# A change to a kernel

A Trainium2 kernel in raw Bass for eight cores. Each change is traced through the code before it is run; then its result is given, and at the end why.

## The inputs

From the reference program:

~~~python
kernel_name = 'mk_seq_postln_d1_jaxref_1024_752de4'
def setup_inputs(seed: int = 0):
    np.random.seed(seed)
    _w = jnp.asarray
    def _L0_attn_setup():
        import jax, jax.numpy as jnp
        import numpy as np
        D_MODEL = 1024
        B, S = (4, 4096)
        def _linear_scan(x_scan, a):
            def combine(l, r):
                al, xl = l
                ar, xr = r
                return (al * ar, ar * xl + xr)
            _, h = jax.lax.associative_scan(combine, (a, x_scan), axis=1)
            return h
        key = jax.random.key(seed)
        ks = jax.random.split(key, 4)
        scale = 1.0 / np.sqrt(D_MODEL)
        return {'x': jax.random.normal(ks[0], (B, S, D_MODEL), dtype=jnp.float32), 'Wg': jax.random.normal(ks[1], (D_MODEL, D_MODEL), dtype=jnp.float32) * scale, 'bg': jnp.zeros((D_MODEL,), dtype=jnp.float32), 'Wv': jax.random.normal(ks[2], (D_MODEL, D_MODEL), dtype=jnp.float32) * scale, 'bv': jnp.zeros((D_MODEL,), dtype=jnp.float32), 'Wd': jax.random.normal(ks[3], (D_MODEL, D_MODEL), dtype=jnp.float32) * scale, 'bd': jnp.ones((D_MODEL,), dtype=jnp.float32)}
    _L0_attn_in = _L0_attn_setup()
    def _L0_ffn_setup():
        import jax, jax.numpy as jnp
        import numpy as np
        DIM = 1024
        def _reference_tuple_inner(x, W_r, W_k, W_v, mu_r, mu_k):
            B, T, C = x.shape
            x_prev = jnp.concatenate([jnp.zeros((B, 1, C), x.dtype), x[:, :-1, :]], axis=1)
            xr = mu_r * x + (1.0 - mu_r) * x_prev
            xk = mu_k * x + (1.0 - mu_k) * x_prev
            r = jax.nn.sigmoid(jnp.einsum('btc,dc->btd', xr, W_r))
            k = jnp.einsum('btc,dc->btd', xk, W_k)
            k_act = jnp.square(jax.nn.relu(k))
            out = r * jnp.einsum('btc,dc->btd', k_act, W_v)
            new_state = x[:, -1, :]
            return (out, new_state)
        key = jax.random.key(seed)
        ks = jax.random.split(key, 6)
        B, T, C = (8, 2048, DIM)
        x = jax.random.normal(ks[0], (B, T, C), dtype=jnp.float32)
        s = 1.0 / np.sqrt(C)
        W_r = jax.random.uniform(ks[1], (C, C), jnp.float32, -s, s)
        W_k = jax.random.uniform(ks[2], (C, C), jnp.float32, -s, s)
        W_v = jax.random.uniform(ks[3], (C, C), jnp.float32, -s, s)
        mu_r = jax.random.uniform(ks[4], (C,), jnp.float32)
        mu_k = jax.random.uniform(ks[5], (C,), jnp.float32)
        return {'x': x, 'W_r': W_r, 'W_k': W_k, 'W_v': W_v, 'mu_r': mu_r, 'mu_k': mu_k}
    _L0_ffn_in = _L0_ffn_setup()
    _d = {
        "L0_attn_x": _L0_attn_in["x"],
        "L0_attn_Wg": _L0_attn_in["Wg"],
        "L0_attn_bg": _L0_attn_in["bg"],
        "L0_attn_Wv": _L0_attn_in["Wv"],
        "L0_attn_bv": _L0_attn_in["bv"],
        "L0_attn_Wd": _L0_attn_in["Wd"],
        "L0_attn_bd": _L0_attn_in["bd"],
        "L0_ffn_W_r": _L0_ffn_in["W_r"],
        "L0_ffn_W_k": _L0_ffn_in["W_k"],
        "L0_ffn_W_v": _L0_ffn_in["W_v"],
        "L0_ffn_mu_r": _L0_ffn_in["mu_r"],
        "L0_ffn_mu_k": _L0_ffn_in["mu_k"],
    }
    _x0 = _d["L0_attn_x"]
    _d["L0_attn_x"] = jax.random.normal(jax.random.fold_in(jax.random.key(seed), 1), (8, 4096, 1024), dtype=_x0.dtype)
    del _x0
    return _d
~~~

## The kernel

This version passes the check below.

~~~python
import contextlib
import numpy as np
import concourse.bass as bass
import concourse.mybir as mybir
from concourse.bass_utils import run_bass_kernel_spmd
F32 = mybir.dt.float32
BF16 = mybir.dt.bfloat16
AF = mybir.ActivationFunctionType
ALU = mybir.AluOpType
D = 1024
NB = 8
T = 8
N = 512
SEQ = T * N
EPS = 1e-5
UNITS = [(t, k) for k in range(NB) for t in (0, 1)] + [(t, k) for t in range(2, T) for k in range(NB)]
UIDX = {tk: u for u, tk in enumerate(UNITS)}
NU = len(UNITS)
NSLOT = NU + NB * T
END = NSLOT + 7
STAT_AT = {0: 17, 1: 22, 2: 27}
STAT_AT.update({t: 8 * t + 9 for t in range(3, T)})
STAT_AT.update({T + t: NU + 8 * t + 9 for t in range(T)})
Q_STATS = {s: q for q, s in STAT_AT.items()}
Q_FIRST = {s + 1: q for q, s in STAT_AT.items()}
Q_SECOND = {s + 2: q for q, s in STAT_AT.items()}
Q_THIRD = {s + 3: q for q, s in STAT_AT.items()}
Q_FOURTH = {s + 4: q for q, s in STAT_AT.items()}
SUM_AT = {}
SQ_AT = {}
for t in range(T):
    for k in range(4):
        free = {1: 18, 2: 23}.get(t, 0)
        SUM_AT.setdefault(max(free, UIDX[(t, 4 + k)] + 1), []).append((t, k))
        SQ_AT.setdefault(max(free, UIDX[(t, 2 * k + 1)] + 2), []).append((t, k))
        SUM_AT.setdefault(NU + 8 * t + 8, []).append((T + t, k))
        SQ_AT.setdefault(NU + 8 * t + (7, 8, 9, 9)[k], []).append((T + t, k))
MIX_AT = {}
for k in range(NB):
    MIX_AT.setdefault(NU - 8 + k, []).append((0, k))
for t in range(1, T):
    for k in range(NB):
        MIX_AT.setdefault(NU + 8 * (t - 1) + min(k, 6), []).append((t, k))
ZUSE = {0: (0, 1), 1: (1, 1), 2: (2, 1), 3: (0, 2), 4: (1, 2), 5: (0, 3), 6: (1, 3), 7: (0, 4)}
def build_nc():
    nc = bass.Bass("TRN2", target_bir_lowering=False)
    xt = nc.dram_tensor("xt", [T, 128, NB * N], F32, kind="ExternalInput").ap()
    wg_d = nc.dram_tensor("wg", [128, 8192], F32, kind="ExternalInput").ap()
    wv_d = nc.dram_tensor("wv", [128, 8192], F32, kind="ExternalInput").ap()
    wd_d = nc.dram_tensor("wd", [128, 8192], F32, kind="ExternalInput").ap()
    wr_d = nc.dram_tensor("wr", [128, 8192], F32, kind="ExternalInput").ap()
    wk_d = nc.dram_tensor("wk", [128, 8192], F32, kind="ExternalInput").ap()
    wo_d = nc.dram_tensor("wvf", [128, 8192], F32, kind="ExternalInput").ap()
    bpk_d = nc.dram_tensor("bpk", [128, 40], F32, kind="ExternalInput").ap()
    yt = nc.dram_tensor("yt", [T, 128, NB * N], F32, kind="ExternalOutput").ap()
    y1d = nc.dram_tensor("y1d", [128, NB * SEQ], F32, kind="Internal").ap()
    y1d3 = y1d.rearrange("p (k n) -> p k n", k=NB)
    es = contextlib.ExitStack()
    with es:
        def sb(name, shape, dt, stack=es):
            return stack.enter_context(nc.sbuf_tensor(name, shape, dt))
        wrb = sb("wrb", [128, 8192], BF16)
        wkb = sb("wkb", [128, 8192], BF16)
        wob = sb("wob", [128, 8192], BF16)
        z0 = sb("z0", [128, NB * (N + 1)], F32)
        z1 = sb("z1", [128, NB * (N + 1)], F32)
        xbf = [sb("xbf0", [128, NB * N], BF16), sb("xbf1", [128, NB * N], BF16)]
        xra = sb("xra", [128, NB * N], BF16)
        y1a = sb("y1a", [128, NB * (N + 1)], F32)
        dif = sb("dif", [128, 2 * N], F32)
        zs = sb("zs", [128, 4 * N], BF16)
        zq = sb("zq", [128, NB * N], BF16)
        var = sb("var", [128, N], F32)
        bpk = sb("bpk_s", [128, 40], F32)
        ones = sb("ones", [128, 128], BF16)
        carry = sb("carry", [128, NB], F32)
        eps = sb("eps", [128, 1], F32)
        part_a = contextlib.ExitStack()
        wgb = sb("wgb", [128, 8192], BF16, part_a)
        wvb = sb("wvb", [128, 8192], BF16, part_a)
        wdb = sb("wdb", [128, 8192], BF16, part_a)
        xres = sb("xres", [128, 4 * N], F32, part_a)
        sg = sb("sg", [128, 3 * N], F32, part_a)
        aa = sb("aa", [128, 3 * N], F32, part_a)
        part_a.close()
        rb = [sb("r0", [128, NB * N], F32), sb("r1", [128, NB * N], F32)]
        kab = [sb("kab0", [128, NB * N], BF16), sb("kab1", [128, NB * N], BF16)]
        xrb = sb("xrb", [128, NB * N], BF16)
        rl = sb("rl", [128, 2 * N], F32)
        bank = [es.enter_context(nc.psum_tensor(f"b{i}", [128, N], F32)) for i in range(6)]
        psm = es.enter_context(nc.psum_tensor("psm", [128, N], F32))
        psq = es.enter_context(nc.psum_tensor("psq", [128, N], F32))
        def sem(name):
            return es.enter_context(nc.semaphore(name))
        s_const, s_bpk = sem("const"), sem("bpk_in")
        s_wa = [sem(f"wa{k}") for k in range(NB)]
        s_wr, s_wk, s_wo = sem("wr_in"), sem("wk_in"), sem("wo_in")
        s_xbf = [sem(f"xbf{i}_in") for i in range(3)]
        s_xres = [sem(f"xres{i}_in") for i in range(4)]
        s_st = [[sem(f"z{i}_out{h}") for h in range(2)] for i in range(3)]
        s_y1 = [sem(f"y1_{k}_in") for k in range(NB)]
        s_yo = [[sem(f"y{i}_out{h}") for h in range(2)] for i in range(2)]
        s_trio, s_grp, s_stat = sem("trio"), sem("grp"), sem("stat")
        s_sg, s_tv, s_sd = sem("sg_done"), sem("tv_done"), sem("sd_done")
        s_msq, s_rs, s_zq = sem("msq"), sem("rs"), sem("zq_done")
        s_rl, s_kab, s_r = sem("rl_done"), sem("kab_done"), sem("r_done")
        s_xs, s_scan, s_var, s_sub, s_app = sem("xs"), sem("scan"), sem("var_done"), sem("sub"), sem("app")
        s_dif, s_mix, s_om = sem("dif_done"), sem("mix"), sem("om")
        s_aff, s_car, s_z, s_zs, s_res = sem("aff"), sem("car"), sem("z_add"), sem("zs_done"), sem("res_add")
        block = es.enter_context(nc.Block())
        zx = wkb[:, :].bitcast(F32)
        y1buf = [y1a, z1]
        xk = [xbf[0], xbf[1]]
        xr = [xra, xrb]
        xin = [xbf[0], xbf[1], xra]
        def blk(t, k):
            return t[:, k * N:(k + 1) * N]
        def ring(t, i, n):
            return t[:, (i % n) * N:(i % n + 1) * N]
        def zcols(q, lo, hi):
            if q >= T:
                return rb[(q - T) % 2][:, lo * N:hi * N]
            if ZUSE[q][0] == 2:
                return zx[:, lo * N:hi * N]
            return (z0, z1)[ZUSE[q][0]][:, lo * N:hi * N]
        def z3(q, h):
            return zcols(q, 4 * h, 4 * h + 4).rearrange("p (k n) -> p k n", k=4)
        def y1now(t, k):
            return y1buf[t % 2][:, k * (N + 1) + 1:(k + 1) * (N + 1)]
        def y1prev(t, k):
            return y1buf[t % 2][:, k * (N + 1):k * (N + 1) + N]
        mean4 = bass.AP(psm, 0, [[N, 128], [0, 4], [1, N]])
        rstd4 = bass.AP(psq, 0, [[N, 128], [0, 4], [1, N]])
        def wt(w, k, kc):
            return w[:, (k * 8 + kc) * 128:(k * 8 + kc + 1) * 128]
        @block.sync
        def _(sp):
            sp.dma_start(out=bpk[:, :], in_=bpk_d).then_inc(s_bpk, 16)
            def load_res(u):
                t, k = UNITS[u]
                if u >= 4:
                    sp.wait_ge(s_z, u - 3)
                sp.dma_start(out=ring(xres, u, 4), in_=xt[t][:, k * N:(k + 1) * N]).then_inc(s_xres[u % 4], 16)
            def load_y1(t, k):
                b, n = ZUSE[t]
                sp.wait_ge(s_st[b][k // 4], 16 * n)
                if t == 0:
                    sp.wait_ge(s_const, 4)
                    sp.dma_start(out=y1now(0, k), in_=y1d3[:, k, 0:N]).then_inc(s_y1[k], 16)
                    return
                b, n = ZUSE[t - 1]
                sp.wait_ge(s_st[b][k // 4], 16 * n)
                if t == 1:
                    sp.wait_ge(s_st[1][0], 16 * ZUSE[6][1])
                    sp.wait_ge(s_st[1][1], 16 * ZUSE[6][1])
                else:
                    sp.wait_ge(s_res, 8 * (t - 2) + k + 1)
                sp.dma_start(out=y1buf[t % 2][:, k * (N + 1):(k + 1) * (N + 1)],
                             in_=y1d3[:, k, t * N - 1:(t + 1) * N]).then_inc(s_y1[k], 16)
            def store(q, h):
                sp.wait_ge(s_app, 2 * q + h + 1)
                if q < T:
                    sp.dma_start(out=y1d3[:, 4 * h:4 * h + 4, q * N:(q + 1) * N],
                                 in_=z3(q, h)).then_inc(s_st[ZUSE[q][0]][h], 16)
                else:
                    sp.dma_start(out=yt[q - T][:, 4 * h * N:(4 * h + 4) * N],
                                 in_=zcols(q, 4 * h, 4 * h + 4)).then_inc(s_yo[(q - T) % 2][h], 16)
            for u in range(3):
                load_res(u)
            for s in range(END):
                if s + 3 < NU:
                    load_res(s + 3)
                if s in Q_THIRD:
                    store(Q_THIRD[s], 0)
                if s in Q_FOURTH:
                    store(Q_FOURTH[s], 1)
                if s == 40:
                    for k in range(NB):
                        load_y1(0, k)
                if s == NU - 1:
                    for k in range(NB):
                        load_y1(1, k)
                if s >= NU and (s - NU) // 8 + 1 < T:
                    t, j = (s - NU) // 8 + 1, (s - NU) % 8
                    if t >= 2:
                        for k in ((0, 1, 2), (3, 4), (5, 6, 7))[j] if j < 3 else ():
                            load_y1(t, k)
            for i in range(2):
                for h in range(2):
                    sp.wait_ge(s_yo[i][h], 16 * (T // 2))
        @block.gpsimd
        def _(g):
            g.memset(ones[:, :], 1.0 / D).then_inc(s_const, 1)
            g.memset(carry[:, :], 0.0).then_inc(s_const, 1)
            g.memset(eps[:, :], EPS).then_inc(s_const, 1)
            g.memset(bass.AP(y1a, 0, [[NB * (N + 1), 128], [N + 1, NB]]), 0.0).then_inc(s_const, 1)
            def load_x(t, h):
                if t >= 3:
                    last = UIDX[(t - 3, NB - 1)]
                    g.wait_ge(s_trio, 3 * last + 3)
                g.dma_start(out=xin[t % 3][:, 4 * h * N:(4 * h + 4) * N],
                            in_=xt[t][:, 4 * h * N:(4 * h + 4) * N]).then_inc(s_xbf[t % 3], 16)
            def load_wa(k):
                cols = slice(k * 1024, (k + 1) * 1024)
                g.dma_start(out=wgb[:, cols], in_=wg_d[:, cols]).then_inc(s_wa[k], 16)
                g.dma_start(out=wvb[:, cols], in_=wv_d[:, cols]).then_inc(s_wa[k], 16)
                g.dma_start(out=wdb[:, cols], in_=wd_d[:, cols]).then_inc(s_wa[k], 16)
            load_x(0, 0)
            load_x(0, 1)
            load_wa(0)
            load_x(1, 0)
            load_x(1, 1)
            for k in range(1, NB):
                load_wa(k)
                if k == 4:
                    load_x(2, 0)
                    load_x(2, 1)
            def affine(u):
                g.wait_ge(s_sd, u + 1)
                g.tensor_scalar(out=ring(aa, u, 3), in0=ring(aa, u, 3), scalar1=0.998, scalar2=0.001,
                                op0=ALU.mult, op1=ALU.add).then_inc(s_aff, 1)
            def z_add(u):
                t, k = UNITS[u]
                g.wait_ge(s_scan, u + 1)
                zb = zcols(t, k, k + 1)
                g.tensor_copy(out=carry[:, k:k + 1], in_=zb[:, N - 1:N]).then_inc(s_car, 1)
                g.wait_ge(s_car, u + 1)
                g.wait_ge(s_xres[u % 4], 16 * (u // 4 + 1))
                g.tensor_tensor(out=zb, in0=zb, in1=ring(xres, u, 4), op=ALU.add).then_inc(s_z, 1)
            def pair_sum(q, k):
                if q < T:
                    g.wait_ge(s_z, UIDX[(q, 4 + k)] + 1)
                else:
                    g.wait_ge(s_res, 8 * (q - T) + 4 + k + 1)
                if q >= 1:
                    g.wait_ge(s_stat, q)
                g.tensor_tensor(out=blk(zs, k), in0=zcols(q, k, k + 1), in1=zcols(q, 4 + k, 5 + k),
                                op=ALU.add).then_inc(s_zs, 1)
            def res_add(t, k):
                g.wait_ge(s_om, 8 * t + k + 1)
                zb = blk(rb[t % 2], k)
                g.tensor_tensor(out=zb, in0=zb, in1=y1now(t, k), op=ALU.add).then_inc(s_res, 1)
            for s in range(END):
                if s < NU:
                    affine(s)
                if 1 <= s <= NU:
                    z_add(s - 1)
                if NU < s <= NSLOT:
                    t, j = (s - 1 - NU) // 8, (s - 1 - NU) % 8
                    for i in range(3 * j, 3 * j + 3):
                        if i >= 16:
                            res_add(t, i - 16)
                for q, k in SUM_AT.get(s, ()):
                    pair_sum(q, k)
                if s in (16, 17, 25, 33, 41):
                    t = {16: 3, 17: 4, 25: 5, 33: 6, 41: 7}[s]
                    load_x(t, 0)
                    load_x(t, 1)
                if s == 19:
                    for c in range(4):
                        cols = slice(c * 2048, (c + 1) * 2048)
                        g.dma_start(out=wrb[:, cols], in_=wr_d[:, cols]).then_inc(s_wr, 16)
                if s == 21:
                    for c in range(4):
                        cols = slice(c * 2048, (c + 1) * 2048)
                        g.dma_start(out=wob[:, cols], in_=wo_d[:, cols]).then_inc(s_wo, 16)
                if s == 35:
                    g.wait_ge(s_st[2][0], 16)
                    g.wait_ge(s_st[2][1], 16)
                    for c in range(4):
                        cols = slice(c * 2048, (c + 1) * 2048)
                        g.dma_start(out=wkb[:, cols], in_=wk_d[:, cols]).then_inc(s_wk, 16)
        @block.scalar
        def _(a):
            a.wait_ge(s_bpk, 16)
            a.wait_ge(s_const, 4)
            def evac(u):
                t, k = UNITS[u]
                b = 3 * (u % 2)
                if u >= 3:
                    a.wait_ge(s_scan, u - 2)
                a.wait_ge(s_trio, 3 * u + 1)
                a.activation(out=ring(sg, u, 3), in_=bank[b][:, :], func=AF.Sigmoid,
                             bias=bpk[:, k:k + 1]).then_inc(s_sg, 1)
                a.wait_ge(s_trio, 3 * u + 2)
                a.activation(out=bank[b + 1][:, :], in_=bank[b + 1][:, :], func=AF.Tanh,
                             bias=bpk[:, 8 + k:9 + k]).then_inc(s_tv, 1)
                a.wait_ge(s_trio, 3 * u + 3)
                a.activation(out=ring(aa, u, 3), in_=bank[b + 2][:, :], func=AF.Sigmoid,
                             bias=bpk[:, 16 + k:17 + k]).then_inc(s_sd, 1)
            def square(q, p):
                if q < T:
                    a.wait_ge(s_z, UIDX[(q, 2 * p + 1)] + 1)
                else:
                    a.wait_ge(s_res, 8 * (q - T) + 2 * p + 2)
                if q >= 1:
                    a.wait_ge(s_stat, q)
                a.activation(out=zq[:, 2 * p * N:(2 * p + 2) * N], in_=zcols(q, 2 * p, 2 * p + 2),
                             func=AF.Square).then_inc(s_zq, 1)
            def square_mean(q):
                a.wait_ge(s_stat, q + 1)
                a.activation(out=var[:, :], in_=psm[:, :], func=AF.Square).then_inc(s_msq, 1)
            def rstd(q):
                a.wait_ge(s_var, q + 1)
                a.activation(out=var[:, :], in_=var[:, :], func=AF.Ln, bias=eps[:, 0:1]).then_inc(s_msq, 1)
                a.wait_ge(s_msq, 2 * q + 2)
                a.activation(out=psq[:, :], in_=var[:, :], func=AF.Exp, scale=-0.5).then_inc(s_rs, 1)
            def relu(n):
                t, k = n // 8, n % 8
                gidx = 24 * t + k
                a.wait_ge(s_grp, gidx + 1)
                if n >= 2:
                    a.wait_ge(s_kab, n - 1)
                a.activation(out=ring(rl, n, 2), in_=bank[gidx % 6][:, :], func=AF.Relu).then_inc(s_rl, 1)
            def relu_square(n):
                t, k = n // 8, n % 8
                a.wait_ge(s_rl, n + 1)
                if t >= 2:
                    a.wait_ge(s_grp, 24 * (t - 2) + 24)
                a.activation(out=blk(kab[t % 2], k), in_=ring(rl, n, 2), func=AF.Square).then_inc(s_kab, 1)
            def gate(n):
                t, k = n // 8, n % 8
                gidx = 24 * t + 8 + k
                a.wait_ge(s_grp, gidx + 1)
                if t >= 2:
                    a.wait_ge(s_yo[t % 2][k // 4], 16 * (t // 2))
                a.activation(out=blk(rb[t % 2], k), in_=bank[gidx % 6][:, :], func=AF.Sigmoid).then_inc(s_r, 1)
            for s in range(END):
                if s in Q_FIRST:
                    square_mean(Q_FIRST[s])
                if s < NU:
                    evac(s)
                elif s < NSLOT:
                    t, j = (s - NU) // 8, (s - NU) % 8
                    for i in range(3 * j, 3 * j + 3):
                        if i < 8:
                            relu(8 * t + i)
                            if i >= 1:
                                relu_square(8 * t + i - 1)
                        elif i < 16:
                            if i == 8:
                                relu_square(8 * t + 7)
                            gate(8 * t + i - 8)
                for q, p in SQ_AT.get(s, ()):
                    square(q, p)
                if s in Q_FIRST:
                    rstd(Q_FIRST[s])
        @block.vector
        def _(v):
            v.wait_ge(s_bpk, 16)
            v.wait_ge(s_const, 4)
            def product(u):
                b = 3 * (u % 2)
                v.wait_ge(s_sg, u + 1)
                v.wait_ge(s_tv, u + 1)
                v.tensor_tensor(out=ring(sg, u, 3), in0=ring(sg, u, 3), in1=bank[b + 1][:, :],
                                op=ALU.mult).then_inc(s_xs, 1)
            def scan(u):
                t, k = UNITS[u]
                v.wait_ge(s_aff, u + 1)
                v.wait_ge(s_xs, u + 1)
                if t >= 1:
                    v.wait_ge(s_car, UIDX[(t - 1, k)] + 1)
                b, n = ZUSE[t]
                if n >= 2:
                    v.wait_ge(s_st[b][k // 4], 16 * (n - 1))
                v.tensor_tensor_scan(out=zcols(t, k, k + 1), data0=ring(aa, u, 3), data1=ring(sg, u, 3),
                                     initial=carry[:, k:k + 1], op0=ALU.mult, op1=ALU.add).then_inc(s_scan, 1)
            def variance(q):
                v.wait_ge(s_msq, 2 * q + 1)
                v.tensor_tensor(out=var[:, :], in0=psq[:, :], in1=var[:, :],
                                op=ALU.subtract).then_inc(s_var, 1)
            def centre(q, h):
                v.wait_ge(s_zs, 4 * q + 4)
                v.wait_ge(s_zq, 4 * q + 4)
                v.tensor_tensor(out=z3(q, h), in0=z3(q, h), in1=mean4, op=ALU.subtract).then_inc(s_sub, 1)
            def scale(q, h):
                v.wait_ge(s_rs, q + 1)
                v.wait_ge(s_sub, 2 * q + h + 1)
                v.tensor_tensor(out=z3(q, h), in0=z3(q, h), in1=rstd4, op=ALU.mult).then_inc(s_app, 1)
            def mix(t, k):
                n = 8 * t + k
                v.wait_ge(s_y1[k], 16 * (t + 1))
                v.tensor_tensor(out=ring(dif, n, 2), in0=y1now(t, k), in1=y1prev(t, k),
                                op=ALU.subtract).then_inc(s_dif, 1)
                v.wait_ge(s_dif, n + 1)
                if t < 2:
                    v.wait_ge(s_trio, 3 * UIDX[(6 + t, NB - 1)] + 3)
                else:
                    v.wait_ge(s_grp, 24 * (t - 2) + 8)
                v.scalar_tensor_tensor(out=blk(xk[t % 2], k), in0=ring(dif, n, 2), scalar=bpk[:, 32 + k:33 + k],
                                       in1=y1prev(t, k), op0=ALU.mult, op1=ALU.add).then_inc(s_mix, 1)
                if t == 1:
                    v.wait_ge(s_z, NU)
                elif t >= 2:
                    v.wait_ge(s_grp, 24 * (t - 2) + 16)
                v.scalar_tensor_tensor(out=blk(xr[t % 2], k), in0=ring(dif, n, 2), scalar=bpk[:, 24 + k:25 + k],
                                       in1=y1prev(t, k), op0=ALU.mult, op1=ALU.add).then_inc(s_mix, 1)
            def gated(t, k):
                gidx = 24 * t + 16 + k
                v.wait_ge(s_r, 8 * t + k + 1)
                v.wait_ge(s_grp, gidx + 1)
                zb = blk(rb[t % 2], k)
                v.tensor_tensor(out=zb, in0=zb, in1=bank[gidx % 6][:, :], op=ALU.mult).then_inc(s_om, 1)
            for s in range(END):
                if s in Q_FIRST:
                    variance(Q_FIRST[s])
                if s < NU:
                    product(s)
                    scan(s)
                elif s < NSLOT:
                    t, j = (s - NU) // 8, (s - NU) % 8
                    for i in range(3 * j, 3 * j + 3):
                        if i >= 16:
                            gated(t, i - 16)
                if s in Q_FIRST:
                    centre(Q_FIRST[s], 0)
                if s in Q_SECOND:
                    centre(Q_SECOND[s], 1)
                if s in Q_THIRD:
                    scale(Q_THIRD[s], 0)
                if s in Q_FOURTH:
                    scale(Q_FOURTH[s], 1)
                for t, k in MIX_AT.get(s, ()):
                    mix(t, k)
        @block.tensor
        def _(p):
            p.wait_ge(s_const, 4)
            def trio(u):
                t, k = UNITS[u]
                b = 3 * (u % 2)
                p.wait_ge(s_wa[k], 48)
                p.wait_ge(s_xbf[t % 3], 32 * (t // 3 + 1))
                for gi, (w, freed) in enumerate(((wgb, s_sg), (wvb, s_xs), (wdb, s_sd))):
                    if u >= 2:
                        p.wait_ge(freed, u - 1)
                    for kc in range(NB):
                        mm = p.matmul(out=bank[b + gi][:, :], lhsT=wt(w, k, kc), rhs=blk(xin[t % 3], kc),
                                      start=(kc == 0), stop=(kc == NB - 1))
                    mm.then_inc(s_trio, 1)
            def group(t, i):
                gidx = 24 * t + i
                kind, k = i // 8, i % 8
                old = gidx - 6
                if old < 0:
                    u = NU - 2 + gidx // 3
                    p.wait_ge((s_sg, s_xs, s_sd)[gidx % 3], u + 1)
                else:
                    p.wait_ge((s_rl, s_r, s_om)[old % 24 // 8], 8 * (old // 24) + old % 8 + 1)
                w = (wkb, wrb, wob)[kind]
                rhs = (xk[t % 2], xr[t % 2], kab[t % 2])[kind]
                if t == 0 and k == 0:
                    p.wait_ge((s_wk, s_wr, s_wo)[kind], 64)
                for kc in range(NB):
                    if kind == 0 and k == 0:
                        p.wait_ge(s_mix, 16 * t + 2 * kc + 1)
                    if kind == 1 and k == 0:
                        p.wait_ge(s_mix, 16 * t + 2 * kc + 2)
                    if kind == 2 and k == 0:
                        p.wait_ge(s_kab, 8 * t + kc + 1)
                    mm = p.matmul(out=bank[gidx % 6][:, :], lhsT=wt(w, k, kc), rhs=blk(rhs, kc),
                                  start=(kc == 0), stop=(kc == NB - 1))
                mm.then_inc(s_grp, 1)
            def stats(q):
                if q >= 1:
                    p.wait_ge(s_app, 2 * q)
                for k in range(4):
                    p.wait_ge(s_zs, 4 * q + k + 1)
                    p.matmul(out=psm[:, :], lhsT=ones[:, :], rhs=blk(zs, k), start=(k == 0), stop=(k == 3))
                for k in range(NB):
                    p.wait_ge(s_zq, 4 * q + k // 2 + 1)
                    mm = p.matmul(out=psq[:, :], lhsT=ones[:, :], rhs=blk(zq, k), start=(k == 0), stop=(k == NB - 1))
                mm.then_inc(s_stat, 1)
            for s in range(END):
                if s < NU:
                    trio(s)
                elif s < NSLOT:
                    t, j = (s - NU) // 8, (s - NU) % 8
                    for i in range(3 * j, 3 * j + 3):
                        group(t, i)
                if s in Q_STATS:
                    stats(Q_STATS[s])
    return nc
def slab_lin(w):
    return np.ascontiguousarray(
        np.asarray(w, np.float32).reshape(8, 128, 8, 128)
        .transpose(1, 2, 0, 3).reshape(128, 8192))
def kernel(L0_attn_x, L0_attn_Wg, L0_attn_bg, L0_attn_Wv, L0_attn_bv, L0_attn_Wd,
           L0_attn_bd, L0_ffn_W_r, L0_ffn_W_k, L0_ffn_W_v, L0_ffn_mu_r, L0_ffn_mu_k):
    x = np.asarray(L0_attn_x, dtype=np.float32)
    B = x.shape[0]
    packs = [np.asarray(a, np.float32).reshape(NB, 128).T
             for a in (L0_attn_bg, L0_attn_bv, L0_attn_bd, L0_ffn_mu_r, L0_ffn_mu_k)]
    bpk = np.ascontiguousarray(np.concatenate(packs, axis=1))
    shared = {
        "wg": slab_lin(L0_attn_Wg),
        "wv": slab_lin(L0_attn_Wv),
        "wd": slab_lin(L0_attn_Wd),
        "wr": slab_lin(np.asarray(L0_ffn_W_r, np.float32).T),
        "wk": slab_lin(np.asarray(L0_ffn_W_k, np.float32).T),
        "wvf": slab_lin(np.asarray(L0_ffn_W_v, np.float32).T),
        "bpk": bpk,
    }
    nc = build_nc()
    in_maps = []
    for b in range(B):
        m = dict(shared)
        m["xt"] = np.ascontiguousarray(
            x[b].reshape(T, N, NB, 128).transpose(0, 3, 2, 1)).reshape(T, 128, NB * N)
        in_maps.append(m)
    res = run_bass_kernel_spmd(nc, in_maps, core_ids=list(range(B)))
    out = np.empty((B, SEQ, D), dtype=np.float32)
    for b in range(B):
        out[b] = np.asarray(res.results[b]["yt"]).reshape(T, 128, NB, N).transpose(0, 3, 2, 1).reshape(SEQ, D)
    return out
~~~

## The check

Each version is built for the chip and then run in the instruction-level simulator with its race detector on. The run must end, and the outputs must be finite and agree with the reference within bounds. A version can fail by a data race, a semaphore race, a deadlock, NaN or inf, wrong values, a read of memory that it has not written, or a refusal by the build. The simulator fills memory that was never written with NaN and refuses most reads of bytes that still belong to an earlier tile. The race detector takes semaphore waits and drains, with what follows from them, as order. Queue order serves between TensorE's matmuls and transposes, except in the row-tile case below; on another engine it does not order a compute instruction's write after an earlier compute instruction's read, whatever the distance. It also counts as data races, when nothing orders them, two engines on one PSUM bank and 32-partition quadrant, reads included; two matmuls from different row tiles of one tiling mode into one bank and quadrant; and two Pool instructions in which different Q7 cores both read or both write the same 16 partitions, the cores being counted from each operand's start partition. A wait on an engine's compute instruction covers its earlier compute instructions. Most reads of SBUF or PSUM bytes last written under another tensor's name are refused, padding included.

## Change 1, to the kernel above

~~~diff
--- before.py
+++ after.py
@@ -18,9 +18,10 @@
 NU = len(UNITS)
 NSLOT = NU + NB * T
 END = NSLOT + 7
-STAT_AT = {0: 17, 1: 22, 2: 27}
-STAT_AT.update({t: 8 * t + 9 for t in range(3, T)})
-STAT_AT.update({T + t: NU + 8 * t + 9 for t in range(T)})
+STAT_AT = {0: 17, 1: 23, 2: 29, 3: 35}
+STAT_AT.update({t: 8 * t + 9 for t in range(4, T)})
+STAT_AT.update({T + t: NU + 8 * t + 10 for t in range(T - 1)})
+STAT_AT[2 * T - 1] = NSLOT + 1
 Q_STATS = {s: q for q, s in STAT_AT.items()}
 Q_FIRST = {s + 1: q for q, s in STAT_AT.items()}
 Q_SECOND = {s + 2: q for q, s in STAT_AT.items()}
@@ -30,17 +31,15 @@
 SQ_AT = {}
 for t in range(T):
     for k in range(4):
-        free = {1: 18, 2: 23}.get(t, 0)
+        free = STAT_AT[t - 1] + 1 if t else 0
         SUM_AT.setdefault(max(free, UIDX[(t, 4 + k)] + 1), []).append((t, k))
         SQ_AT.setdefault(max(free, UIDX[(t, 2 * k + 1)] + 2), []).append((t, k))
         SUM_AT.setdefault(NU + 8 * t + 8, []).append((T + t, k))
         SQ_AT.setdefault(NU + 8 * t + (7, 8, 9, 9)[k], []).append((T + t, k))
 MIX_AT = {}
-for k in range(NB):
-    MIX_AT.setdefault(NU - 8 + k, []).append((0, k))
 for t in range(1, T):
     for k in range(NB):
-        MIX_AT.setdefault(NU + 8 * (t - 1) + min(k, 6), []).append((t, k))
+        MIX_AT.setdefault(NU + 8 * (t - 1) + (0, 1, 1, 2, 3, 4, 5, 5)[k], []).append((t, k))
 ZUSE = {0: (0, 1), 1: (1, 1), 2: (2, 1), 3: (0, 2), 4: (1, 2), 5: (0, 3), 6: (1, 3), 7: (0, 4)}
 def build_nc():
     nc = bass.Bass("TRN2", target_bir_lowering=False)
@@ -105,13 +104,13 @@
         s_msq, s_rs, s_zq = sem("msq"), sem("rs"), sem("zq_done")
         s_rl, s_kab, s_r = sem("rl_done"), sem("kab_done"), sem("r_done")
         s_xs, s_scan, s_var, s_sub, s_app = sem("xs"), sem("scan"), sem("var_done"), sem("sub"), sem("app")
-        s_dif, s_mix, s_om = sem("dif_done"), sem("mix"), sem("om")
+        s_dif, s_xk, s_xr, s_om = sem("dif_done"), sem("xk_mix"), sem("xr_mix"), sem("om")
         s_aff, s_car, s_z, s_zs, s_res = sem("aff"), sem("car"), sem("z_add"), sem("zs_done"), sem("res_add")
         block = es.enter_context(nc.Block())
         zx = wkb[:, :].bitcast(F32)
         y1buf = [y1a, z1]
-        xk = [xbf[0], xbf[1]]
-        xr = [xra, xrb]
+        xk = [xra, xbf[1]]
+        xr = [xbf[0], xrb]
         xin = [xbf[0], xbf[1], xra]
         def blk(t, k):
             return t[:, k * N:(k + 1) * N]
@@ -180,10 +179,10 @@
                 if s == NU - 1:
                     for k in range(NB):
                         load_y1(1, k)
-                if s >= NU and (s - NU) // 8 + 1 < T:
-                    t, j = (s - NU) // 8 + 1, (s - NU) % 8
-                    if t >= 2:
-                        for k in ((0, 1, 2), (3, 4), (5, 6, 7))[j] if j < 3 else ():
+                if s >= NU + 7:
+                    t, j = (s - NU - 7) // 8 + 2, (s - NU - 7) % 8
+                    if t < T and j < 3:
+                        for k in ((0, 1), (2, 3, 4), (5, 6, 7))[j]:
                             load_y1(t, k)
             for i in range(2):
                 for h in range(2):
@@ -378,24 +377,27 @@
                 v.wait_ge(s_rs, q + 1)
                 v.wait_ge(s_sub, 2 * q + h + 1)
                 v.tensor_tensor(out=z3(q, h), in0=z3(q, h), in1=rstd4, op=ALU.mult).then_inc(s_app, 1)
-            def mix(t, k):
-                n = 8 * t + k
+            def difference(t, k, n):
                 v.wait_ge(s_y1[k], 16 * (t + 1))
                 v.tensor_tensor(out=ring(dif, n, 2), in0=y1now(t, k), in1=y1prev(t, k),
                                 op=ALU.subtract).then_inc(s_dif, 1)
                 v.wait_ge(s_dif, n + 1)
+            def mix_k(t, k, n):
                 if t < 2:
-                    v.wait_ge(s_trio, 3 * UIDX[(6 + t, NB - 1)] + 3)
+                    v.wait_ge(s_trio, 3 * UIDX[((5, 7)[t], NB - 1)] + 3)
                 else:
                     v.wait_ge(s_grp, 24 * (t - 2) + 8)
                 v.scalar_tensor_tensor(out=blk(xk[t % 2], k), in0=ring(dif, n, 2), scalar=bpk[:, 32 + k:33 + k],
-                                       in1=y1prev(t, k), op0=ALU.mult, op1=ALU.add).then_inc(s_mix, 1)
-                if t == 1:
+                                       in1=y1prev(t, k), op0=ALU.mult, op1=ALU.add).then_inc(s_xk, 1)
+            def mix_r(t, k, n):
+                if t == 0:
+                    v.wait_ge(s_trio, 3 * UIDX[(6, NB - 1)] + 3)
+                elif t == 1:
                     v.wait_ge(s_z, NU)
-                elif t >= 2:
+                else:
                     v.wait_ge(s_grp, 24 * (t - 2) + 16)
                 v.scalar_tensor_tensor(out=blk(xr[t % 2], k), in0=ring(dif, n, 2), scalar=bpk[:, 24 + k:25 + k],
-                                       in1=y1prev(t, k), op0=ALU.mult, op1=ALU.add).then_inc(s_mix, 1)
+                                       in1=y1prev(t, k), op0=ALU.mult, op1=ALU.add).then_inc(s_xr, 1)
             def gated(t, k):
                 gidx = 24 * t + 16 + k
                 v.wait_ge(s_r, 8 * t + k + 1)
@@ -421,8 +423,19 @@
                     scale(Q_THIRD[s], 0)
                 if s in Q_FOURTH:
                     scale(Q_FOURTH[s], 1)
+                if NU - 15 <= s < NU - 7:
+                    k = s - NU + 15
+                    difference(0, k, k)
+                    mix_k(0, k, k)
+                if NU - 7 <= s < NU + 1:
+                    k = s - NU + 7
+                    difference(0, k, 8 + k)
+                    mix_r(0, k, 8 + k)
                 for t, k in MIX_AT.get(s, ()):
-                    mix(t, k)
+                    n = 8 * t + 8 + k
+                    difference(t, k, n)
+                    mix_k(t, k, n)
+                    mix_r(t, k, n)
         @block.tensor
         def _(p):
             p.wait_ge(s_const, 4)
@@ -453,9 +466,9 @@
                     p.wait_ge((s_wk, s_wr, s_wo)[kind], 64)
                 for kc in range(NB):
                     if kind == 0 and k == 0:
-                        p.wait_ge(s_mix, 16 * t + 2 * kc + 1)
+                        p.wait_ge(s_xk, 8 * t + kc + 1)
                     if kind == 1 and k == 0:
-                        p.wait_ge(s_mix, 16 * t + 2 * kc + 2)
+                        p.wait_ge(s_xr, 8 * t + kc + 1)
                     if kind == 2 and k == 0:
                         p.wait_ge(s_kab, 8 * t + kc + 1)
                     mm = p.matmul(out=bank[gidx % 6][:, :], lhsT=wt(w, k, kc), rhs=blk(rhs, kc),
~~~

### Trace

1. The diff, hunk by hunk.
- `STAT_AT` becomes 17, 23, 29, 35, 41, 49, 57, 65, then 74, 82, ..., 122, and 129 for q=15.
- `SUM_AT`/`SQ_AT`: `free` becomes `STAT_AT[t-1]+1`. `MIX_AT` loses t=0, and its offsets become (0,1,1,2,3,4,5,5).
- `s_mix` is split into `s_xk` and `s_xr`.
- `xk=[xra, xbf[1]]`, `xr=[xbf[0], xrb]`.
- SP issues `load_y1(t>=2)` from slot 71+8(t-2), k split 2/3/3.
- `mix` becomes `difference`, `mix_k`, `mix_r`. For t=0, `mix_k` runs in slots 49..56 and `mix_r` in 57..64, with n shifted by 8 from t=1 on.
- PE waits on `s_xk`/`s_xr` at 8t+kc+1.

2. Stats slots. NU=64, NSLOT=128, END=135. The last scale is at 129+4=133, inside END. The smallest gap is 6 slots, so the Q_ maps do not collide. Does `stats(1)` at 23 hang on `s_app>=2`? `scale(0,1)` is in V slot 21, so no. For q=4, the last square is in ACT slot 41 after `evac(41)`. PE runs `trio(41)` before `stats(4)`, so that is no cycle. For q=8, the sums are in slot 72, the squares in 71, 72, 73, 73, and the stats in 74.

3. Reuse of z buffers with later stats. q=3 (z0) stores in SP slots 38 and 39, and `scan(40)` waits `s_st[0][0]>=32`. SP slot 39 first does `load_res(42)`, which needs s_z>=39, that is `z_add(38)`, available after V slot 38. There is no cycle. q=2 (zx) stores in 32 and 33, and Pool waits for both stores at slot 35 before it loads `wkb`. q=4 stores in 44/45 ahead of scan(48), and q=5 in 52/53 ahead of scan(56). These close by the `s_st` waits.

4. New homes of xk/xr for t=0. The last x tile in xra is tile 5 (units 40..47). `mix_k(0)` waits `s_trio >= 3*47+3`=144. The last tile in xbf[0] is tile 6 (unit 55), and `mix_r(0)` waits 168. xbf[1] last holds tile 7, and t=1 waits 192. For t=2 the waits are s_grp 8 (kind 0 finished with xra) and 16 (kind 1 finished with xbf[0]). Each matches its reader.

5. The dif ring and its counter. n runs 0..7, 8..15, then 16 for (1,0). In slot 64 the `mix_r(0,7)` block (n=15) precedes the MIX_AT loop (n=16), so `s_dif>=n+1` matches. Is overwriting `ring(dif, n, 2)` ordered after the reads for n-2? `v.wait_ge(s_dif, n)` for difference n-1 was issued after those reads and covers them.

6. y1 loads. `load_y1(2,0..1)` in SP slot 71 needs s_res 1, 2, which Pool gives in slot 70. k=2..4 in slot 72 needs Pool slot 71, and k=5..7 in 73 needs Pool slot 72. `mix(2,·)` reads them in V slots 72..77, each after its load. The mix reads of y1a for t=0 precede `gated(0,0)` in slot 69, so `s_res` covers them. At t=7 the loads are in 111..113 and the mixes in 112..117. No cycle is seen.

7. Which waits went away? Previously `group(0,0)` waited `s_mix` up to 15, which is the first increment of `mix(0,7)` in V slot 63, placed after `product(63)` and `scan(63)` on V. Now `p.wait_ge(s_xk, 8*t+kc+1)` ends at 8, given by `mix_k(0,7)` in V slot 56. That covers V's work only up to unit 56. Question: did something in slot 64 rest on that coverage of unit 63?

8. Overlays, in bytes per partition from the start of part_a.
- Part A: wgb 0, wvb 16384, wdb 32768, xres 49152 (8192 long), sg 57344 (3×2048), aa 63488.
- After `part_a.close()`: r0 0, r1 16384, kab0 32768, kab1 40960, xrb 49152, rl 57344 (2×2048).

So rl slot 0 is exactly sg slot 0, and rl slot 1 is sg slot 1. Unit 63 uses sg slot 63%3=0.

9. The write: `relu(0)` is the first thing ACT does in slot 64. It writes `ring(rl, 0, 2)` = bytes 57344..59391. VectorE's accesses are `product(63)`, which reads and writes `ring(sg, 63, 3)`, and `scan(63)`, which reads it as data1. What precedes `relu(0)`?
- Its only wait is `a.wait_ge(s_grp, 1)`, since `s_kab` is waited only for n>=2.
- `group(0,0)` waits s_sg>=63 (u=62), s_wk 64 and s_xk 1..8. The s_sg increment is ACT's own, and the s_xk one is V slot 56.
- Earlier on PE, `trio(63)` waits s_sg, s_xs and s_sd >= 62: `product(61)` at most. PE's stats(6) was in slot 57.
- Earlier on ACT, `evac(63)` waits s_scan>=61, and `square(7,2)` in slot 63 waits s_z>=62, so `scan(61)` and `z_add(61)`. Pool's own waits up to that point reach `affine(62)`, not a later scan.

None of these reaches product(63) or scan(63). ACT's wait for s_grp does follow `trio(63)`, but that only says that the inputs of `evac(63)` exist, not that V has read its own.

10. Could group(0,0) be held back by V in another way? Bank 0 for gidx 0 is released by `s_sg`, so V is not in the chain. The first group that waits s_xs>=64 is gidx 4. The first whose own waits cover scan(63) is `group(0,8)`, whose last `s_xr` waits reach V slots 63 and 64. `relu(0)` needs neither, and `relu(2)`, again on slot 0, needs only group(0,2). Before the change, `mix(0,7)` sat behind scan(63) and closed the hole. The race is therefore new.

11. Remaining overlays. `relu(1)` hits sg slot 1 (unit 61). group(0,1) waits s_xs>=63, and product(62) follows scan(61), so that is ordered. kab0 over wdb: `relu_square(0)` follows group(0,0), which is behind trio(63) on PE. r0 over wgb is likewise ordered. xrb over xres waits `s_z>=NU`. These hold.

12. Weighing. Step counts, new buffers and the y1 schedule hold, and no deadlock was found. The fault is that moving the t=0 mixes earlier strips group(0,0) of its hold on scan(63). `relu(0)` on ScalarE then overwrites sg slot 0 against VectorE's product(63) and scan(63) with no semaphore path. Even if the timing leaves the values right, the missing order exists on every schedule, so the forecast is a data race in SBUF.

Verdict before the run: it fails with a data race (chance of passing: 5 in 100).

### Result

The version read memory that it had not written, or went out of bounds.

~~~text
RuntimeError: Attempt to read data for sbuf tensor sg (id: 27) accessed memory that's potentially conflicting with
  - rl (line 60, 
~~~

## Trying a fix

Steps 8 to 10 found this fault: the refused read of `sg` is likely unit 63's on VectorE, its bytes already holding `rl` (the message is cut after "line 60,"). The repair has to supply ScalarE's wait for `scan(63)` before `relu(0)`, leaving the early mixes alone.

~~~diff
--- before.py
+++ after.py
@@ -311,4 +311,6 @@
                 if n >= 2:
                     a.wait_ge(s_kab, n - 1)
+                elif n == 0:
+                    a.wait_ge(s_scan, NU)
                 a.activation(out=ring(rl, n, 2), in_=bank[gidx % 6][:, :], func=AF.Relu).then_inc(s_rl, 1)
             def relu_square(n):
~~~

`s_scan` reaches 64 only after `scan(63)`, and that wait also covers `product(63)`, so both readers of `sg` finish before `relu(0)`. ScalarE has already issued `evac(63)`, and Pool's `affine(63)` needs only that, so the wait closes no cycle. `s_scan` gains no later count. The remaining risk is a second fault behind the first, in the moved y1 loads or the stats slots; the overlays and waits recounted there hold, which makes a pass likely. Chance of passing: 88 in 100.

The patched version passed the check.

The pass confirms that ScalarE lacked an order after `scan(63)`; it does not show which read was refused, and the patched version was not run on a chip. The patch cures the fault with just the missing order. It gives up the overlap of `relu(0)` with the end of the last scan and keeps the whole change. The same wait in `group(0, 0)` on TensorE would also serve, but would hold its matmuls too.

## Why change 1 failed

The check states the rule: most reads of SBUF or PSUM bytes last written under another tensor's name are refused. Before the change, `group(0, 0)` waited for `s_mix >= 15`, given by `mix(0, 7)` behind `scan(63)` in VectorE's queue. A chip would be exposed too: the Trainium skill's architecture overview says that engines run in parallel and synchronize only through semaphores. Relu values could enter the last scan of tile 7, chunk 7.

The trace in hindsight. Steps 7 to 10 reached the real pair; step 12 picked the wrong class. It argued "the missing order exists on every schedule, so the forecast is a data race", which assumes that the race detector reports first.

The check has a separate rule for reads under another name. The overlay in step 8 has two names and the late access is a read, so that rule applies as soon as `relu(0)` lands first. No step asked which came first in time. After `trio(63)`, `scan(63)` needs `evac(63)`, `product(63)` and Pool's `affine(63)`, while `relu(0)` needs the 8 matmuls of `group(0, 0)` and, ahead of it in ScalarE's queue, `evac(63)` and `square(7, 2)`, neither of which waits for `product(63)` or `scan(63)`. That makes a late read plausible, though exact times are not printed.

Step 10 has a small omission where it says that `relu(2)` needs only `group(0,2)`: besides `s_grp`, `relu(2)` also waits for `s_kab >= 1`. That still does not reach unit 63.

To carry over. When a change moves an instruction earlier in its queue and its semaphore also ordered a buffer overlay, check the last reader of the old tensor against the first writer of the new one. If the two have different names and the reader can come late, weigh a refused read beside a reported race.
